# A change to a kernel

A Trainium2 kernel in raw Bass for eight cores. Each change is traced through the code before it is run; then its result is given, and at the end why.

## The inputs

From the reference program:

~~~python
kernel_name = 'mk_seq_preln_d1_jaxref_1024_ed2715'
def setup_inputs(seed: int = 0):
    np.random.seed(seed)
    _w = jnp.asarray
    def _L0_attn_setup():
        import jax, jax.numpy as jnp
        import numpy as np
        B, S, E, H = (2, 2048, 1024, 16)
        D = E // H
        key = jax.random.key(seed)
        ks = jax.random.split(key, 8)
        hidden_states = jax.random.normal(ks[0], (B, S, E), dtype=jnp.float32)
        Wq = jax.random.normal(ks[1], (E, E), dtype=jnp.float32) * 0.02
        Wk = jax.random.normal(ks[2], (E, E), dtype=jnp.float32) * 0.02
        Wv = jax.random.normal(ks[3], (E, E), dtype=jnp.float32) * 0.02
        bq = jnp.zeros((E,), jnp.float32)
        bk = jnp.zeros((E,), jnp.float32)
        bv = jnp.zeros((E,), jnp.float32)
        eye = jnp.eye(E, dtype=jnp.float32)
        Wfq = eye + jax.random.normal(ks[4], (E, E), dtype=jnp.float32) * 0.02
        Wfk = eye + jax.random.normal(ks[5], (E, E), dtype=jnp.float32) * 0.02
        bfq = jnp.zeros((E,), jnp.float32)
        bfk = jnp.zeros((E,), jnp.float32)
        return dict(hidden_states=hidden_states, Wq=Wq, bq=bq, Wk=Wk, bk=bk, Wv=Wv, bv=bv, Wfq=Wfq, bfq=bfq, Wfk=Wfk, bfk=bfk)
    _L0_attn_in = _L0_attn_setup()
    def _L0_ffn_setup():
        import jax, jax.numpy as jnp
        import numpy as np
        HIDDEN = 1024
        INNER = 4096
        def _weight_quant(w):
            scale = 1.0 / jnp.clip(jnp.mean(jnp.abs(w)), 1e-05)
            wq = jnp.clip(jnp.round(w * scale), -1.0, 1.0) / scale
            return w + jax.lax.stop_gradient(wq - w)
        def _act_quant(x):
            scale = 127.0 / jnp.clip(jnp.max(jnp.abs(x), axis=-1, keepdims=True), 1e-05)
            xq = jnp.clip(jnp.round(x * scale), -128.0, 127.0) / scale
            return x + jax.lax.stop_gradient(xq - x)
        def _bitlinear(x, w):
            return jnp.einsum('bsi,oi->bso', _act_quant(x), _weight_quant(w))
        key = jax.random.key(seed)
        k0, k1, k2, k3 = jax.random.split(key, 4)
        x = jax.random.normal(k0, (4, 2048, HIDDEN), dtype=jnp.float32)
        w_gate = jax.random.normal(k1, (INNER, HIDDEN), dtype=jnp.float32) / np.sqrt(HIDDEN)
        w_up = jax.random.normal(k2, (INNER, HIDDEN), dtype=jnp.float32) / np.sqrt(HIDDEN)
        w_down = jax.random.normal(k3, (HIDDEN, INNER), dtype=jnp.float32) / np.sqrt(INNER)
        return {'x': x, 'w_gate': w_gate, 'w_up': w_up, 'w_down': w_down}
    _L0_ffn_in = _L0_ffn_setup()
    _d = {
        "L0_attn_hidden_states": _L0_attn_in["hidden_states"],
        "L0_attn_Wq": _L0_attn_in["Wq"],
        "L0_attn_bq": _L0_attn_in["bq"],
        "L0_attn_Wk": _L0_attn_in["Wk"],
        "L0_attn_bk": _L0_attn_in["bk"],
        "L0_attn_Wv": _L0_attn_in["Wv"],
        "L0_attn_bv": _L0_attn_in["bv"],
        "L0_attn_Wfq": _L0_attn_in["Wfq"],
        "L0_attn_bfq": _L0_attn_in["bfq"],
        "L0_attn_Wfk": _L0_attn_in["Wfk"],
        "L0_attn_bfk": _L0_attn_in["bfk"],
        "L0_ffn_w_gate": _L0_ffn_in["w_gate"],
        "L0_ffn_w_up": _L0_ffn_in["w_up"],
        "L0_ffn_w_down": _L0_ffn_in["w_down"],
    }
    _x0 = _d["L0_attn_hidden_states"]
    _d["L0_attn_hidden_states"] = jax.random.normal(jax.random.fold_in(jax.random.key(seed), 1), (4, 4096, 1024), dtype=_x0.dtype)
    del _x0
    return _d
~~~

## The kernel

This version passes the check below. Parts that the changes do not touch are left out, as marked.

~~~python
import numpy as np
import ml_dtypes
import concourse.bass as bass
import concourse.mybir as mybir
from concourse.bass_utils import run_bass_kernel_spmd
from contextlib import ExitStack
F32 = mybir.dt.float32
F16 = mybir.dt.float16
BF16 = mybir.dt.bfloat16
I32 = mybir.dt.int32
F8 = mybir.dt.float8e4
AX = mybir.AxisListType.X
ALU = mybir.AluOpType
ACTF = mybir.ActivationFunctionType
bfd = ml_dtypes.bfloat16
D = 1024
CH = D // 128
DI = 4096
NPAIR = 8
PSTR = 130
EPS = 1e-5
TQ = 16
TKV = 32
NQ = TQ * 128
ROUND32 = 12582912.0
ROUND16 = 1536.0
DEFER = 5
NE = 8
NWST = 4
NWF = 3
NP1 = 0
NTAIL = 4
NRET = 3
NPRE = 3
LAG = 3
AD = 5
FD = 4
NXF = 6
class Queue:
    def __init__(self, e, sems):
        self.e, self.sems, self.met, self.held, self.n = e, sems, {}, None, 0
    def wait_ge(self, name, value):
        if value <= self.met.get(name, 0):
            return
        self.met[name] = value
        if self.held:
            self.e.wait_ge(*self.held)
        self.held = (self.sems[name], value)
    def put(self, inst, done=None, by=1):
        if self.held:
            inst.wait_op(self.held[0], self.held[1], "sem-ge")
            self.held = None
        if done:
            inst.then_inc(self.sems[done], by)
        return inst
    def tick(self, inst, own):
        self.put(inst, own)
        self.n += 1
        return self.n
    def after(self, own, n):
        self.wait_ge(own, n)
SEMS = """
# ... lines 63 to 72 left out
def build_nc():
    nc = bass.Bass("TRN2", target_bir_lowering=False,
                   dynamic_dma_scratch_size=1024)
    def ext(name, shape, dt=F32):
        return nc.dram_tensor(name, shape, dt, kind="ExternalInput")
# ... lines 78 to 84 left out
    y_out = nc.dram_tensor("y", [NQ, D], F32, kind="ExternalOutput")
    s_eq = nc.dram_tensor("s_eq", [TQ * D, 128], BF16, kind="Internal")
    s_aq = nc.dram_tensor("s_aq", [TQ * D, 128], BF16, kind="Internal")
    s_hq = nc.dram_tensor("s_hq", [TQ * DI, 128], BF16, kind="Internal")
    top = [1152]
    def region(size):
        top[0] += size
        assert top[0] <= 229344, top[0]
        return top[0] - size
    def sb(name, n, dt, off):
        return nc.alloc_sbuf_tensor_at(name, [128, n], dt, offset=off)
# ... lines 96 to 130 left out
    wcq = sb("wcq", CH * D, BF16, rWC)
# ... lines 132 to 146 left out
    NEQ = len(eqs)
    def eq_buf(t):
        return xT_of(TQ + t) if t > TQ - DEFER else eqs[t % NEQ]
# ... lines 150 to 164 left out
    kvs = sb("kvs", NPAIR * PSTR, BF16, rKV)
# ... lines 166 to 171 left out
    def hqT_at(t, c):
        if t % 3 < 2:
            b = (hqTa, hqTb)[t % 3]
        else:
            b, c = (hqTc, hqTd)[c // 16], c % 16
        return b, c * 128
    def turn(t):
        return t - 1 if t > 1 else 0
    def xf(t, a=0, b=D):
        if t == 1:
            return xone[:, a:b]
        s = turn(t) % NXF
        r = xr if s < 4 else xr2
        s = s % 4
        return r[:, s * D + a:s * D + b]
    def xh_of(i):
        return xhs[i % 2 if i < NE else 0]
    def xT_of(i):
        return xTs[i if i < NE else (i - NE) % 5]
    def vraw(i):
        return vra[:, i * D:(i + 1) * D] if i < 4 else vrb[i - 4][...]
    st = ExitStack()
    ps = st.enter_context(nc.psum_tensor("ps", [128, 4096], F32))
    S = {n: st.enter_context(nc.semaphore(n)) for n in SEMS}
    AB = [ps[:, 0:1024], ps[:, 1024:2048], ps[:, 3072:4096]]
    G = [ps[:, 0:512], ps[:, 512:1024]]
    U = [ps[:, 1024:1536], ps[:, 1536:2048]]
    T = ps[:, 2048:2560]
    Tb, Th = T.bitcast(BF16), T.bitcast(F16)
    KB = [ps[:, 2560:3072], ps[:, 3072:3584], ps[:, 3584:4096]]
    def bank4(i):
        return ps[:, 1024 * i:1024 * i + 512].bitcast(BF16)
    wnat3 = wnat[...].rearrange("p (j d) -> p j d", d=D)
    def rows(name, j, dst):
        return (name, j, w_in[name].ap()[j * 128:(j + 1) * 128, :],
                lambda s: s, dst[:, j * D:(j + 1) * D])
    def block(b, h):
        return ("wk", 2 * b + h,
                w_in["wk"].ap()[h * 512:(h + 1) * 512,
                                b * 256:(b + 1) * 256]
                .rearrange("(j p) c -> p j c", p=128),
                lambda s: s.rearrange("p (j c) -> p j c", c=256),
                wnat3[:, 4 * h:4 * h + 4, b * 256:(b + 1) * 256])
# ... lines 215 to 219 left out
    NC = len(pieces)
    NV = 24
    piece_no = {(c[0], c[1]): n for n, c in enumerate(pieces)}
    EARLY = (NV, NV + 1, NV + 2, NV + 4)
    def slot_of(n):
        return stage[:, (n % 8) * D:(n % 8 + 1) * D]
    def on_dve(n):
        return n >= 8 and (n % 2 == 0 if n < NV else n % 4 != 3)
    def cast_by(n):
        if n >= NV and n % 4 == 1:
            return "castp"
        return "castv" if on_dve(n) else "casta"
# ... lines 232 to 235 left out
    def cast_of(name, j):
        return cast_at[piece_no[name, j]]
    WI = [wg_in, wu_in, wd_in]
    def unit_src(w, u):
        if w < 2:
            c, h = u // 2, u % 2
            return WI[w].ap()[c * 128:(c + 1) * 128, h * 2048:(h + 1) * 2048]
        return wd_in.ap()[u * 256:(u + 1) * 256, :].rearrange(
            "(c p) i -> p c i", p=128)
    def unit_dst(w, u):
        return (wg8, wu8, wd8)[w][:, u * 2048:(u + 1) * 2048]
# ... lines 247 to 254 left out
    NA = len(units)
    units += [(1, 2, u) for u in range(NP1, 16)] + [(2, 2, u) for u in range(16)]
    unit_no = {k: n for n, k in enumerate(units)}
    NU = len(units)
    cq_slot = {5 + m: m for m in range(9)}
    slot_q = {i: i - TQ for i in range(TQ, TKV - DEFER)}
    late_q = list(range(TQ - DEFER, TQ))
# ... lines 262 to 291 left out
    for n, s in enumerate(wslot_of):
        if s is None:
            loaded[n] = (f"dR{units[n][1]}{units[n][2]}", 16)
        else:
            same = [m for m in range(n) if wslot_of[m] == s]
            prev_in_slot[n] = same[-1] if same else None
            loaded[n] = (f"dW{s}", 16 * len(same) + 16)
    last_x = max(m for m in range(NU) if wslot_of[m] == NWST - 1)
    last_w = max(unit_no[2, w, u] for w in range(2) for u in range(16))
    scaled = {n: sum(1 for m in range(n + 1) if units[m][0] == 2)
              for n in range(NU)}
    order_of_scale = {1: 1, 0: 2, 2: 3}
    def wslot(n):
        s = wslot_of[n]
        if s is None:
            k = units[n][2] - 16 + NRET
            return keep[units[n][1]][:, k * 2048:(k + 1) * 2048]
        return wst[:, s * 2048:(s + 1) * 2048]
    def start_unit(q, n):
        p_, w, u = units[n]
        dst = wslot(n)
        if w == 2:
            dst = dst.rearrange("p (c i) -> p c i", i=D)
        if wslot_of[n] is None:
            if w == 0:
                q.wait_ge("BK", 2)
            else:
                q.wait_ge(*cast_at[NC - 1])
                q.wait_ge(*cast_at[NC - 2])
                q.wait_ge(*cast_at[NC - 3])
        elif prev_in_slot[n] is not None:
            q.wait_ge("unit", prev_in_slot[n] + 1)
        q.put(q.e.dma_start(dst, unit_src(w, u)), loaded[n][0], 16)
    seq = [("V", i) for i in range(4, NE)] + [("CK", m) for m in range(CH)]
    seq += ["BK", ("K", 0), ("K", 1)]
    for i in range(TKV):
# ... lines 328 to 333 left out
        if i == TKV - 1:
            seq.append(("Q", late_q[0]))
        elif i:
            seq.append(("K", i + 1))
    seq.append(("Q", late_q[1]))
    seq.append(("Q", late_q[2]))
    bank_of = {k: n % 2 for n, k in enumerate(seq)}
    bank_of["Q", late_q[3]], bank_of["Q", late_q[4]] = 0, 2
    def raw_done(i):
        return ("VRv", 1) if i == 2 else ("VRa", i + 1 if i < 2 else i)
    def cke_done(m):
        return ("CKv" if m % 2 == 0 else "CKa", m // 2 + 1)
    def store_eq(q, t):
        q.put(q.e.dma_start(
            s_eq.ap()[t * D:(t + 1) * D, :].rearrange("(c n) k -> n c k", n=128),
            eq_buf(t)[...].rearrange("p (c k) -> p c k", k=128)),
            eqs_done(t)[0], 16)
    def x_done(i):
        return f"dX{i % 4}", 16 * (i // 4 + 1)
    def x2in_done(t):
        if t == 1:
            return "dXone", 16
        s, k = turn(t) % NXF, turn(t) // NXF
        return ((f"dX{s}", 16 * (8 + k + 1)) if s < 4 else
                (f"dF{s}", 16 * (k + 1)))
    def y_done(t):
        if t == 1:
            return "dYone", 16
        return f"dY{turn(t) % NXF}", 16 * (turn(t) // NXF + 1)
    def eqs_done(t):
        return f"dE{t % NEQ}", 16 * (t // NEQ + 1)
    def aq_done(t):
        return f"dB{t % 2}", 16 * ((t - AD) // 2 + 1)
    def eld_done(t):
        return f"dL{t % 2}", 16 * (t // 2 + 1)
    def ctx_bank(t, part):
        return KB[part] if t <= FD + 1 else (KB[0], T, KB[0])[part]
    def downs(t):
        return () if t < FD else range(FD - LAG + 1) if t == FD else (t - LAG,)
    lg1 = lg[:, D:2 * D]
    lq_at = {t: lg1 for t in range(TQ - DEFER + 1)}
# ... lines 375 to 378 left out
    def xsrc(i):
        t, src = (i, x_oth) if i < TQ else (i - TQ, x_own)
        return src.ap()[t * 128:(t + 1) * 128, :]
    def tensor(e):
        pe = Queue(e, S)
        free = [raw_done(0), raw_done(1), ("cm", 3)]
        t_free = [raw_done(2)]
        def product(key, lhs, rhs, freed, row=None):
            b = bank_of[key]
            pe.wait_ge(*free[b])
            free[b] = freed
            for h in range(2):
                if h == 1 and row:
                    xt(row)
                for c in range(CH):
                    pe.put(e.matmul(AB[b][:, 512 * h:512 * h + 512], lhs(c),
                                    rhs[:, c * D + 512 * h:c * D + 512 * h + 512],
                                    start=(c == 0), stop=(c == CH - 1)),
                           key[0] if h == 1 and c == CH - 1 else None)
        def x_lhs(i):
            x = xT_of(i)
            return lambda c: x[:, c * 128:c * 128 + 128]
        def col_lhs(m):
            return lambda c: wnat[:, c * D + m * 128:c * D + m * 128 + 128]
        def bias_sum(k, b):
            pe.wait_ge("bsum", CH * (k + 1))
            pe.wait_ge(*free[b])
            for h in range(2):
                pe.put(e.matmul(AB[b][:, 512 * h:512 * h + 512], ones[...],
                                bacc[:, 512 * h:512 * h + 512], start=True,
                                stop=True), "BK" if h else None)
        def transposes(i, out):
            pe.wait_ge("XH", i + 1)
            pe.wait_ge("ids", 16)
            for c in range(CH):
                pe.put(e.transpose(out[:, c * 128:(c + 1) * 128],
                                   xh_of(i)[:, c * 128:(c + 1) * 128], identb[...]),
                       "XT" if c == CH - 1 else None)
        def v4(i, j):
            pe.wait_ge("XTe", i + 1)
            pe.wait_ge(*cast_of("wvT", j))
            for h in range(2):
                pe.put(e.matmul(
                    ps[:, 1024 * i + 512 * h:1024 * i + 512 * h + 512],
                    xT_of(i)[:, j * 128:j * 128 + 128],
                    wv[:, j * D + 512 * h:j * D + 512 * h + 512],
                    start=(j == 0), stop=(j == CH - 1)),
                    "V" if h == 1 and j == CH - 1 else None)
        def xt(i):
            pe.wait_ge(*t_free[0])
            transposes(i, Tb)
            t_free[0] = ("XTe", i + 1)
        def kv(i):
            s = i % 2
            pe.wait_ge("VRv", 1)
            pe.wait_ge(*raw_done(3))
            pe.wait_ge("VC", i + 1)
            for pr in range(NPAIR):
                pe.put(e.matmul(
                    KB[pr // 3][:, PSTR * (pr % 3):PSTR * (pr % 3) + 129],
                    ek[:, s * D + pr * 128:s * D + pr * 128 + 128],
                    vst[:, s * 1040 + pr * PSTR:s * 1040 + pr * PSTR + 129],
                    start=(i == 0 and pr % 3 == 0),
                    stop=(i == TKV - 1 and pr in (2, 5, 7))),
                    "KV" if pr == NPAIR - 1 else None)
        def k_(i):
            pe.wait_ge("XTe", i + 1)
            pe.wait_ge(*cke_done(7))
            pe.wait_ge(*cke_done(6))
            product(("K", i), x_lhs(i), wck, ("TK", i + 1))
        def v_(i, row=None):
            pe.wait_ge("XTe", i + 1)
            product(("V", i), x_lhs(i), wv,
                    raw_done(i) if i < NE else ("VC", i + 1), row)
        def q_(t):
            pe.wait_ge("CQe", 8)
            product(("Q", t), x_lhs(TQ + t), wcq, ("TQ", t + 1))
        def mean(w):
            pe.wait_ge("msum", order_of_scale[w])
            pe.wait_ge(*t_free[0])
            pe.put(e.matmul(T[:, 0:1], ones[...], msum[:, w:w + 1], start=True,
                            stop=True), "MN")
            t_free[0] = ("mean", order_of_scale[w])
        x_in = [9.9, 12.9, 16.3, 21.1]
        w_in_at = [9.8, 11.4, 14.6, 16.2, 19.4, 21.0, 22.6, 24.2]
        order4 = [(x_in[i] - 1.4, i, -1) for i in range(4)]
        order4 += [(max(x_in[i], w_in_at[j]), i, j) for i in range(4)
                   for j in range(CH)]
        for _, i, j in sorted(order4):
            if j < 0:
                transposes(i, bank4(i))
            elif j < 6:
                v4(i, j)
        for i in (2, 0, 1, 3):
            v4(i, 6)
        v4(2, 7)
        v4(0, 7)
        v4(1, 7)
        xt(4)
        v4(3, 7)
        for i in range(4, NE):
            v_(i, i + 1 if i + 1 < NE else None)
        for m in range(CH):
            for j in (7, 6):
                pe.wait_ge(*cast_of("wfkT", j))
            for j in (2 * (m // 2), 2 * (m // 2) + 1):
                pe.wait_ge(*cast_of("wk", j))
            product(("CK", m), col_lhs(m), wfT, cke_done(m))
        bias_sum(0, bank_of["BK"])
        free[bank_of["BK"]] = ("BKe", 1)
        k_(0)
        k_(1)
        for i in range(TKV):
# ... lines 492 to 497 left out
            if i in cq_slot:
                m = cq_slot[i]
                if m < 8:
                    pe.wait_ge(*cast_of("wq", 7))
                    pe.wait_ge(*cast_of("wfqT", 7))
                    pe.wait_ge(*cast_of("wfqT", 6))
                    product(("CQ", m), col_lhs(m), wfT, ("CQe", m + 1))
                else:
                    bias_sum(1, bank_of["CQ", m])
# ... lines 507 to 509 left out
            if i == TKV - 1:
                q_(late_q[0])
            elif i:
                k_(i + 1)
            if i >= NE:
                kv(i)
            elif i:
                kv(i - 1)
            if NE <= i + 2 < TKV:
                xt(i + 2)
        q_(late_q[1])
        def ctx(t, part, bank):
            prs = range(3 * part, min(3 * part + 3, NPAIR))
            pe.wait_ge("kvsv", 1)
            pe.wait_ge("kvsa", 1)
            pe.wait_ge(*eld_done(t))
            for k, pr in enumerate(prs):
                pe.put(e.matmul(
                    bank[:, PSTR * k:PSTR * k + PSTR],
                    eld[t % 2][:, pr * 128:pr * 128 + 128],
                    kvs[:, pr * PSTR:pr * PSTR + PSTR],
                    start=(k == 0), stop=(pr in (2, 5, 7))),
                    "ctx" if pr in (2, 5, 7) else None)
        def aq_transposes(t):
            pe.wait_ge(*t_free[0])
            pe.wait_ge("idh", 16)
            pe.wait_ge("aq16", t + 1)
            for c in range(CH):
                pe.put(e.transpose(Th[:, c * 128:(c + 1) * 128],
                                   aq16[:, c * 128:(c + 1) * 128], identh[...]),
                       "AT" if c == CH - 1 else None)
            t_free[0] = ("aqT", t + 1)
        def down(t, h):
            if t:
                pe.wait_ge("y", 2 * (t - 1) + h + 1)
            else:
                pe.wait_ge("cm", 3 * (FD + 1) + 2 + h)
            for c in range(32):
                b, o = hqT_at(t, c)
                pe.wait_ge(f"dG{c // 16}{t % 3}", 16 * (t // 3 + 1))
                pe.wait_ge("unit", unit_no[2, 2, c // 2] + 1)
                pe.put(e.matmul(
                    KB[1 + h], b[:, o:o + 128],
                    wd8[:, c * D + 512 * h:c * D + 512 * h + 512],
                    start=(c == 0), stop=(c == 31)),
                    "down" if c == 31 else None)
        def half(t, oc, out, w8, done):
            a = aqT[:, (t % 2) * D:(t % 2 + 1) * D]
            for c in range(CH):
                pe.put(e.matmul(
                    out, a[:, c * 128:c * 128 + 128],
                    w8[:, c * DI + 512 * oc:c * DI + 512 * oc + 512],
                    start=(c == 0), stop=(c == CH - 1)),
                    done if c == CH - 1 else None)
        for p in range(3):
            ctx(0, p, KB[p])
        q_(late_q[2])
        q_(late_q[3])
        q_(late_q[4])
        aq_transposes(0)
        ctx(1, 0, KB[0])
        for t in range(TQ):
            if 0 < t <= FD:
                pe.wait_ge("cm", 3 * t + 3)
                for k in range(3):
                    ctx(t + 1, k, KB[k])
            for oc in range(8):
                b = oc % 2
                k = 8 * t + oc
                if k < 2:
                    pe.wait_ge("TQ", late_q[3] + 1)
                else:
                    pe.wait_ge("silu", k - 1)
                if t < AD:
                    pe.wait_ge("aqT", t + 1)
                else:
                    pe.wait_ge(*aq_done(t))
                pe.wait_ge("unit", last_w + 1)
                half(t, oc, G[b], wg8, "G")
                if t + 1 < AD and oc == 7:
                    aq_transposes(t + 1)
                if k < 2:
                    pe.wait_ge("TQ", late_q[2] + 1)
                else:
                    pe.wait_ge("h", k - 1)
                half(t, oc, U[b], wu8, "U")
                if t == 2 and oc == 0:
                    mean(2)
                if oc == 0 and (t == 0 or FD < t < TQ - 1):
                    if t == 0:
                        pe.wait_ge("TQ", late_q[4] + 1)
                        ctx(t + 1, 1, KB[1])
                        ctx(t + 1, 2, KB[2])
                    else:
                        pe.wait_ge("cm", 3 * t + 3)
                        ctx(t + 1, 0, KB[0])
                        pe.wait_ge(*t_free[0])
                        ctx(t + 1, 1, T)
                        t_free[0] = ("cm", 3 * (t + 1) + 2)
                if FD < t < TQ - 1 and oc == 1:
                    pe.wait_ge("cm", 3 * (t + 1) + 1)
                    ctx(t + 1, 2, KB[0])
            for d in downs(t):
                down(d, 0)
# ... lines 614 to 617 left out
    def sync(e):
        sp = Queue(e, S)
        def load(sem, out, in_):
            sp.put(e.dma_start(out, in_), sem, 16)
        def load_x(i):
            if i >= 4:
                sp.wait_ge("XH", i - 3)
            load(x_done(i)[0], xr[:, (i % 4) * D:(i % 4 + 1) * D], xsrc(i))
        def load_bias(n, dst):
            load(n, dst[...], b_in[n].ap().rearrange("(a d) -> a d", a=1)
                 .broadcast_to([128, D]))
        def load_piece(n):
            if n >= 8:
                sp.wait_ge(*cast_at[n - 8])
            load(f"dS{n % 8}", pieces[n][3](slot_of(n)), pieces[n][2])
# ... lines 633 to 655 left out
        def load_xf(t):
            k = turn(t)
            if t == 1:
                sp.wait_ge(*eqs_done(2 * NEQ - 3))
                sp.wait_ge(*eqs_done(2 * NEQ - 2))
            elif k < 4:
                sp.wait_ge("XH", TKV - 3 + k)
            elif k < NXF:
                sp.wait_ge("unit", last_x + 1)
            else:
                sp.wait_ge(*y_done(t - NXF if t > NXF + 1 else 0))
            load(x2in_done(t)[0], xf(t), xsrc(TQ + t))
        for i in range(TKV):
# ... lines 669 to 677 left out
            if 4 <= i < TKV - 4:
                load_x(i + 4)
            elif i >= TKV - 4:
                load_xf(i + 4 - TKV)
            for n in slot_units[i]:
                if n > 4 and wslot_of[n] is not None:
                    start_unit(sp, n)
        def load_eld(t):
            if t >= 2:
                sp.wait_ge("ctx", 3 * (t - 2) + 3)
            elif t == 1:
                sp.wait_ge("KV", TKV)
            sp.wait_ge(*eqs_done(t))
            sp.put(e.dma_start(eld[t % 2][...],
                               s_eq.ap()[t * D:(t + 1) * D, :], transpose=True),
                   eld_done(t)[0], 16)
        def store_y(t):
            sp.wait_ge("y", 2 * t + 2)
            sp.put(e.dma_start(y_out.ap()[t * 128:(t + 1) * 128, :], xf(t)),
                   y_done(t)[0], 16)
        def aq_move(t):
# ... lines 699 to 707 left out
            sp.put(e.dma_start(aqT[:, s * D:(s + 1) * D],
                               s_aq.ap()[t * D:(t + 1) * D, :], transpose=True),
                   aq_done(t)[0], 16)
        def hq_rows(t, h):
            o = t * DI + 2048 * h
            return s_hq.ap()[o:o + 2048, :]
        def hq_out(t):
            for h in range(2):
                sp.wait_ge("hq", 4 * t + 2 * h + 2)
                sp.put(e.dma_start(
                    hq_rows(t, h).rearrange("(c n) k -> n c k", n=128),
                    hqs[:, 2048 * h:2048 * h + 2048].rearrange(
                        "p (c k) -> p c k", k=128)), f"dH{h}", 16)
        def hq_back(t):
            for h in range(2):
                if t >= 3:
                    sp.wait_ge("down", 2 * (t - 3) + 2)
                if t == 2 and h == 0:
                    sp.wait_ge(*y_done(1))
                sp.wait_ge("Q", TQ)
                sp.wait_ge("EQ", TQ - 1)
                for k in range(NEQ):
                    sp.wait_ge(*eqs_done(TQ - 1 - k))
                sp.wait_ge(f"dH{h}", 16 * (t + 1))
                b, o = hqT_at(t, 16 * h)
                sp.put(e.dma_start(b[:, o:o + 2048], hq_rows(t, h),
                                   transpose=True), f"dG{h}{t % 3}", 16)
        load_eld(0)
        for n in range(NA, NA + NWF):
            start_unit(sp, n)
        load_eld(1)
        load_xf(4)
        load_xf(5)
        for t in range(TQ):
            if t + 2 < TQ:
                load_eld(t + 2)
            if t == 0:
                for k in late_q[1:]:
                    sp.wait_ge("EQ", k + 1)
                    store_eq(sp, k)
            if t == FD:
                hq_back(1)
            if t:
                hq_out(t - 1)
            if t == FD - 1:
                hq_back(0)
            for d in downs(t - 1):
                store_y(d)
            if t == 2:
                load_xf(NXF)
            if NXF < t + 2 < TQ:
                load_xf(t + 2)
            if t == FD + 1:
                hq_back(2)
            if t > FD:
                hq_back(t - 2)
            if AD <= t + 1 < TQ:
                aq_move(t + 1)
        hq_back(TQ - 2)
        hq_out(TQ - 1)
        hq_back(TQ - 1)
        for t in range(TQ - 1 - LAG, TQ):
            store_y(t)
# ... lines 771 to 773 left out
    def vector(e):
        v = Queue(e, S)
        def cast(n):
            name, j, _, view, out = pieces[n]
            v.wait_ge(f"dS{n % 8}", 16 * (n // 8 + 1))
            if n >= NV:
                v.wait_ge("BK", 1)
            v.put(e.tensor_copy(out, view(slot_of(n))), "castv")
        def stats(i):
            s = i % 4
            v.wait_ge(*x_done(i))
            for h in range(2):
                k = v.tick(e.bn_stats(
                    bnst[:, s * 12 + 6 * h:s * 12 + 6 * h + 6],
                    xr[:, s * D + 512 * h:s * D + 512 * h + 512]), "dve")
            v.after("dve", k)
            v.put(e.bn_aggr(mv[:, 2 * s:2 * s + 2],
                            bnst[:, s * 12:s * 12 + 12]), "mv")
        def x_hat(i):
            s = i % 4
            v.wait_ge("r", i + 1)
            if i >= NE:
                v.wait_ge("XT", i)
            elif i >= 2:
                v.wait_ge("XT", i - 1)
            v.put(e.tensor_scalar(
                xh_of(i)[...], xr[:, s * D:(s + 1) * D], mv[:, 2 * s:2 * s + 1],
                rr[:, s:s + 1], op0=ALU.subtract, op1=ALU.mult), "XH")
        def xt_out(i):
            v.wait_ge("XT", i + 1)
            v.put(e.tensor_copy(xT_of(i)[...], bank4(i) if i < 4 else Tb), "XTe")
        def tk(i):
            v.wait_ge("K", i + 1)
            v.wait_ge("BKe", 1)
            if i:
                v.wait_ge("EK", i)
            v.put(e.tensor_tensor(lg[:, 0:D], AB[bank_of["K", i]], bkc[...],
                                  op=ALU.add), "TK")
            v.wait_ge("TK", i + 1)
            v.put(e.reduce_max(nm[:, i % 2:i % 2 + 1], lg[:, 0:D], axis=AX,
                               negate=True), "MK")
        def tq(t):
            v.wait_ge("Q", t + 1)
            v.wait_ge("CQe", 9)
            if 0 < t <= TQ - DEFER:
                v.wait_ge("EQ", t)
            elif t == late_q[1]:
                v.wait_ge("EK", TKV)
            elif t == late_q[3]:
                v.wait_ge("EQ", late_q[0] + 1)
            v.put(e.tensor_tensor(lq_at[t], AB[bank_of["Q", t]], bqc[...],
                                  op=ALU.add), "TQ")
        def mq(t):
            v.wait_ge("TQ", t + 1)
            if t >= 6:
                v.wait_ge("EQ", t - 5)
            v.put(e.reduce_max(nm[:, 2 + t % 6:3 + t % 6], lq_at[t], axis=AX,
                               negate=True), "MQ")
        def cke(m):
            v.wait_ge("CK", m + 1)
            v.put(e.tensor_copy(wck[:, m * D:(m + 1) * D],
                                AB[bank_of["CK", m]]), "CKv")
        def cqe(m):
            b = AB[bank_of["CQ", m]]
            if m < 8:
                v.wait_ge("CQ", m + 1)
                v.wait_ge("VE", m // 2 + 1)
                v.put(e.tensor_copy(wcq[:, m * D:(m + 1) * D], b), "CQe")
            else:
                v.wait_ge("BK", 2)
                v.wait_ge("bfq", 16)
                v.put(e.tensor_tensor(bqc[...], bqc[...], b, op=ALU.add), "CQe")
        def mean1(w):
            v.wait_ge("unit", unit_no[1, w, 15] + 1)
            v.put(e.reduce_sum(msum[:, w:w + 1], absc[:, 16 * w:16 * w + 16],
                               axis=AX), "msum")
        def mean2(w):
            v.wait_ge("MN", order_of_scale[w])
            v.put(e.tensor_scalar(
                msum[:, 12 + w:13 + w], T[:, 0:1], 1.0 / (D * DI), EPS,
                op0=ALU.mult, op1=ALU.max), "mean")
            v.wait_ge("mean", order_of_scale[w])
            v.put(e.reciprocal(msum[:, 4 + w:5 + w], msum[:, 12 + w:13 + w]),
                  "scale")
            v.put(e.tensor_scalar(
                msum[:, 8 + w:9 + w], msum[:, 12 + w:13 + w],
                1.0 / 127.0 if w < 2 else 1.0, None, op0=ALU.mult), "deq")
# ... lines 861 to 873 left out
        def rz_(i):
            v.wait_ge("EK", i + 1)
            v.put(e.reciprocal(rz[:, i % 2:i % 2 + 1], zk[:, i % 2:i % 2 + 1]),
                  "rz")
        v.put(e.memset(ones[...], 1.0), "memset")
        v.put(e.memset(cst[:, 0:1], EPS), "memset")
        v.put(e.memset(cst[:, 1:2], -ROUND32), "memset")
        v.put(e.memset(kvs[...], 0.0), "memset")
        stats(0)
        x_hat(0)
# ... lines 884 to 960 left out
        pv = KB[0][:, 0:3 * PSTR].rearrange("p (c k) -> p c k", k=PSTR)
        kv = kvs[:, 0:3 * PSTR].rearrange("p (c k) -> p c k", k=PSTR)
        for h in range(2):
            p0 = 64 * h
# ... lines 965 to 969 left out
        mq(late_q[0])
        tq(late_q[1])
        def ctx(t, part, bank):
            npr = 3 if part < 2 else 2
            r = rden[:, 6 * part:6 * part + 2 * npr]
            pv = bank[:, 0:npr * PSTR].rearrange("p (c k) -> p c k", k=PSTR)
            o = tmp[:, 384 * part:384 * part + npr * 128]
            x2 = xf(t, 384 * part, 384 * part + npr * 128)
            n = 3 * t + part + 1
            v.wait_ge("ctx", n)
            v.put(e.reciprocal(r.rearrange("p (c k) -> p c k", k=2),
                               pv[:, :, 128:130]), "rden")
            v.wait_ge("rden", n)
            v.put(e.tensor_tensor(
                o.rearrange("p (c h k) -> p c h k", h=2, k=64),
                pv[:, :, 0:128].rearrange("p c (h k) -> p c h k", k=64),
                r.rearrange("p (c h k) -> p c h k", h=2, k=1)
                .broadcast_to([128, npr, 2, 64]), op=ALU.mult), "cm")
            v.wait_ge("cm", n)
            v.wait_ge("xb", t + 1)
            v.put(e.tensor_tensor(x2, x2, o, op=ALU.add), "x2")
        def ln2a(t):
            x2 = xf(t)
            v.wait_ge("x2", 3 * t + 3)
            for h in range(2):
                k = v.tick(e.bn_stats(bn2[:, 6 * h:6 * h + 6],
                                      x2[:, 512 * h:512 * h + 512]), "dve")
            v.after("dve", k)
            v.put(e.bn_aggr(mv2[...], bn2[...]), "mv2")
            v.wait_ge("mv2", t + 1)
            if t:
                v.wait_ge("aq16", t)
            v.put(e.tensor_scalar(tmp[...], x2, mv2[:, 0:1], None,
                                  op0=ALU.subtract), "xc")
# ... lines 1004 to 1028 left out
        def ln2c(t):
            s = 8 * (t % 2)
            v.wait_ge("xc", t + 1)
            k = v.tick(e.tensor_reduce(l2[:, s + 1:s + 2], tmp[...], axis=AX,
                                       op=ALU.max, apply_absolute_value=True),
                       "dve")
            v.after("dve", k)
            if t:
                v.wait_ge("r2", t)
            else:
                v.wait_ge("r2a", 1)
            v.put(e.tensor_scalar(
                l2[:, s + 2:s + 3], l2[:, s + 1:s + 2], l2[:, s:s + 1], EPS,
                op0=ALU.mult, op1=ALU.max), "mxr")
            v.wait_ge("mxr", t + 1)
            k = v.tick(e.reciprocal(l2[:, s + 3:s + 4], l2[:, s + 2:s + 3]),
                       "dve")
            v.after("dve", k)
            v.put(e.tensor_scalar(
                l2[:, s + 4:s + 5], l2[:, s + 3:s + 4], l2[:, s:s + 1], 127.0,
                op0=ALU.mult, op1=ALU.mult), "f2")
            v.wait_ge("deq", 2)
            for k in range(2):
                v.put(e.tensor_scalar(
                    l2[:, s + 5 + k:s + 6 + k], l2[:, s + 2:s + 3],
                    msum[:, 8 + k:9 + k], None, op0=ALU.mult), "sgu")
        def aqt(t):
            s = t % 2
            v.wait_ge("AT", t + 1)
            v.put(e.tensor_scalar(aqT[:, s * D:(s + 1) * D], Th, -ROUND16, None,
                                  op0=ALU.add), "aqT")
        def aq_row(t):
            v.wait_ge("aq16", t + 1)
            v.put(e.tensor_scalar(aq16[...].bitcast(BF16), aq16[...], -ROUND16,
                                  None, op0=ALU.add), "aqb")
        for p in range(3):
            ctx(0, p, KB[p])
        ln2a(0)
        ln2c(0)
        tq(late_q[2])
        tq(late_q[3])
        mq(late_q[1])
        aqt(0)
        mq(late_q[2])
        tq(late_q[4])
        mq(late_q[3])
        mq(late_q[4])
        def y_(t, h):
            x2 = xf(t, 512 * h, 512 * h + 512)
            d = 8 * (t % 8)
            if h == 0:
                v.wait_ge("hc", t + 1)
                v.wait_ge("deq", 3)
                k = v.tick(e.tensor_scalar(
                    hsc[:, d + 3:d + 4], hsc[:, d + 1:d + 2], msum[:, 10:11],
                    None, op0=ALU.mult), "dve")
                v.after("dve", k)
            v.wait_ge("down", 2 * t + h + 1)
            v.put(e.scalar_tensor_tensor(
                x2, KB[1 + h], hsc[:, d + 3:d + 4], x2, op0=ALU.mult,
                op1=ALU.add), "y")
        def h_(t, oc):
# ... lines 1091 to 1095 left out
            if t:
                v.wait_ge("hq", 4 * (t - 1) + k + 1)
            elif k > 1:
                v.wait_ge("EQ", late_q[2 * k - 2] + 1)
            v.put(e.scalar_tensor_tensor(
# ... lines 1101 to 1103 left out
            if oc % 2:
                v.wait_ge("h", n)
                v.put(e.tensor_reduce(
                    hmx[:, s2 + k:s2 + k + 1], hmid[:, D * k:D * k + D],
                    axis=AX, op=ALU.max, apply_absolute_value=True), "hmx")
        def h_scale(t):
            s, s2 = 8 * (t % 8), 4 * (t % 2)
            v.wait_ge("hmx", 4 * t + 4)
            k = v.tick(e.tensor_reduce(hsc[:, s:s + 1], hmx[:, s2:s2 + 4],
                                       axis=AX, op=ALU.max), "dve")
            v.after("dve", k)
            v.put(e.tensor_scalar(hsc[:, s + 1:s + 2], hsc[:, s:s + 1], EPS,
                                  1.0 / 127.0, op0=ALU.max, op1=ALU.mult), "hc")
            v.wait_ge("hc", t + 1)
            v.put(e.reciprocal(hsc[:, s + 2:s + 3], hsc[:, s + 1:s + 2]), "hs")
        for t in range(TQ):
            if 0 < t <= FD:
                for k in range(3):
                    ctx(t + 1, k, ctx_bank(t + 1, k))
            for oc in range(8):
# ... lines 1124 to 1126 left out
                if t + 1 < TQ:
                    if oc == 0 and not 0 < t <= FD:
                        ctx(t + 1, 0, ctx_bank(t + 1, 0))
                        ctx(t + 1, 1, ctx_bank(t + 1, 1))
                    if oc == 1 and not 0 < t <= FD:
                        ctx(t + 1, 2, ctx_bank(t + 1, 2))
                    if oc == 2:
# ... lines 1134 to 1138 left out
                    if oc == 6 and t + 1 < AD:
                        aqt(t + 1)
                    elif oc == 6:
                        aq_row(t + 1)
            h_scale(t)
# ... lines 1144 to 1151 left out
    def scalar(e):
        a = Queue(e, S)
        last_junk = [0]
        def rstd(i):
            s = i % 4
            a.wait_ge("memset", 4)
            a.wait_ge("mv", i + 1)
            k = a.tick(e.activation(lnv[:, s:s + 1], mv[:, 2 * s + 1:2 * s + 2],
                                    ACTF.Ln, bias=cst[:, 0:1], scale=1.0), "act")
            a.after("act", k)
            a.put(e.activation(rr[:, s:s + 1], lnv[:, s:s + 1], ACTF.Exp,
                               bias=0.0, scale=-0.5), "r")
        def cast(n):
            name, j, _, view, out = pieces[n]
            a.wait_ge(f"dS{n % 8}", 16 * (n // 8 + 1))
            if n >= NV:
                a.wait_ge("BK", 1)
            a.put(e.activation(out, view(slot_of(n)), ACTF.Copy, bias=0.0,
                               scale=1.0), "casta")
        def v_raw(i):
            b = (ps[:, 1024 * i:1024 * i + 1024] if i < 4 else
                 AB[bank_of["V", i]])
            a.wait_ge("V", i + 2 if i < 2 else i + 1)
            a.put(e.activation(vraw(i), b, ACTF.Copy, bias=0.0, scale=1.0),
                  "VRa")
        def cke(m):
            a.wait_ge("CK", m + 1)
            a.put(e.activation(wck[:, m * D:(m + 1) * D], AB[bank_of["CK", m]],
                               ACTF.Copy, bias=0.0, scale=1.0), "CKa")
# ... lines 1181 to 1239 left out
        def ek_(i):
            a.wait_ge("MK", i + 1)
            if i >= 2:
                a.wait_ge("KV", i - 1)
            a.put(e.activation(
                ek[:, (i % 2) * D:(i % 2 + 1) * D], lg[:, 0:D], ACTF.Exp,
                bias=nm[:, i % 2:i % 2 + 1], scale=1.0,
                accum_out=zk[:, i % 2:i % 2 + 1]), "EK")
        def ve(i):
            s = i % 2
            b = vraw(i) if i < NE else AB[bank_of["V", i]]
            o = vst[:, s * 1040:(s + 1) * 1040].rearrange(
                "p (c k) -> p c k", k=PSTR)
            if i < NE:
                a.wait_ge(*raw_done(i))
            else:
                a.wait_ge("V", i + 1)
            if i >= 2:
                a.wait_ge("KV", i - 1)
            a.wait_ge("rz", i + 1)
            a.put(e.activation(
                o[:, :, 0:128], b.rearrange("p (c k) -> p c k", k=128),
                ACTF.Copy, bias=0.0, scale=rz[:, s:s + 1]), "VE")
            a.put(e.activation(
                o[:, :, 128:129],
                rz[:, s:s + 1].rearrange("p (c k) -> p c k", c=1)
                .broadcast_to([128, NPAIR, 1]), ACTF.Copy, bias=0.0,
                scale=1.0), "VC")
# ... lines 1268 to 1276 left out
                bias=nm[:, 2 + t % 6:3 + t % 6], scale=1.0), "EQ")
            if t <= TQ - DEFER:
                a.wait_ge("EQ", t + 1)
                store_eq(a, t)
        def tail_unit(k):
            unit(NA + k)
            start_unit(a, NA + k + NWF)
        ek_(0)
        ve(0)
        ek_(1)
        for i in range(TKV):
            us = slot_units[i]
            if i:
                ve(i)
            for w in (1, 0):
                if i == (14, 7)[w]:
                    for u in kept:
                        start_unit(a, unit_no[1, w, u])
            if i < 4:
                for n in range(NV + 4 * i, NV + 4 * i + 4):
                    if cast_by(n) == "casta":
                        cast(n)
            for n in us[0:1]:
                unit(n)
            if NE <= i + 3 < TKV:
                rstd(i + 3)
            if i in slot_q:
                eq_(slot_q[i])
            for n in us[1:2]:
                unit(n)
            if 0 < i < TKV - 1:
# ... lines 1308 to 1313 left out
        for b in (1, 2):
            npr = 3 if b < 2 else 2
            pv = KB[b][:, 0:npr * PSTR].rearrange("p (c k) -> p c k", k=PSTR)
            kv = kvs[:, 3 * b * PSTR:(3 * b + npr) * PSTR].rearrange(
                "p (c k) -> p c k", k=PSTR)
            for h in range(2):
# ... lines 1320 to 1336 left out
        def aq(t):
            s = 8 * (t % 2)
            a.wait_ge("f2", t + 1)
            if t > AD:
                a.wait_ge("dA", 16 * (t - AD))
            elif t:
                a.wait_ge("AT", t)
            a.put(e.activation(aq16[...], tmp[...], ACTF.Copy, bias=ROUND16,
                               scale=l2[:, s + 4:s + 5]), "aq16")
# ... lines 1346 to 1349 left out
        def silu_(t, oc):
            s, n = 8 * (t % 2), 8 * t + oc + 1
            a.wait_ge("sgu", 2 * t + 1)
            if n > 2:
                a.wait_ge("h", n - 2)
            elif n == 2:
                a.wait_ge(*eqs_done(late_q[0]))
            else:
# ... lines 1358 to 1362 left out
        def hq_(t, g):
            if t:
                a.wait_ge(f"dH{g // 2}", 16 * t)
            else:
                a.wait_ge("EQ", TQ - 1)
            a.wait_ge("hr", 4 * t + g + 1)
            a.put(e.activation(
                hqs[:, g * D:(g + 1) * D], hmid[:, g * D:(g + 1) * D],
                ACTF.Copy, bias=-ROUND32, scale=1.0), "hq")
        for t in range(TQ):
            us = ffn_units.get(t, {})
            for oc in range(8):
                if 0 < t <= FD and oc < 2:
                    hq_(t - 1, 2 * oc)
                    silu_(t, oc)
# ... lines 1378 to 1382 left out
                if oc in us:
                    unit(us[oc])
                    if us[oc] + NWF < NU:
                        start_unit(a, us[oc] + NWF)
            if t >= FD:
                for g in range(4):
                    hq_(t, g)
    def gpsimd(e):
        g = Queue(e, S)
        def unit(n):
            p_, w, u = units[n]
            if p_ == 1:
                return
            b = wslot(n)
            if wslot_of[n] is None:
                g.wait_ge("unit", unit_no[1, w, u] + 1)
            else:
                g.wait_ge(*loaded[n])
            g.wait_ge("scale", order_of_scale[w])
            g.put(e.tensor_scalar(b, b, msum[:, 4 + w:5 + w], ROUND32,
                                  op0=ALU.mult, op1=ALU.add), "usc")
        def x_bias(t):
            g.wait_ge("bv", 16)
            g.wait_ge(*x2in_done(t))
            g.put(e.tensor_tensor(xf(t), xf(t), bvb[...], op=ALU.add), "xb")
        def h_round(t, k):
            o = hmid[:, k * D:(k + 1) * D]
            s = 8 * (t % 8) + 2
            g.wait_ge("hs", t + 1)
            g.put(e.tensor_scalar(o, o, hsc[:, s:s + 1], ROUND32, op0=ALU.mult,
                                  op1=ALU.add), "hr")
        def cast(n):
            name, j, _, view, out = pieces[n]
            g.wait_ge(f"dS{n % 8}", 16 * (n // 8 + 1))
            g.wait_ge("BK", 1)
            g.put(e.tensor_copy(out, view(slot_of(n))), "castp")
# ... lines 1419 to 1444 left out
def _layouts(inputs):
    def f32(n):
        return np.asarray(inputs[n], np.float32)
    hs = f32("L0_attn_hidden_states")
    B, S, _ = hs.shape
# ... lines 1450 to 1475 left out
def kernel(**inputs):
    nc = build_nc()
    res = run_bass_kernel_spmd(nc, _layouts(inputs), core_ids=list(range(8)))
    B, S, E = inputs["L0_attn_hidden_states"].shape
    out = np.empty((B, S, E), np.float32)
    half = S // 2
    for c in range(2 * B):
        b, h = c // 2, c % 2
        out[b, h * half:(h + 1) * half] = res.results[c]["y"]
    return out
~~~

## The check

Each version is built for the chip and then run in the instruction-level simulator with its race detector on. The run must end, and the outputs must be finite and agree with the reference within bounds. A version can fail by a data race, a semaphore race, a deadlock, NaN or inf, wrong values, a read of memory that it has not written, or a refusal by the build. The simulator fills memory that was never written with NaN and refuses most reads of bytes that still belong to an earlier tile. The race detector takes semaphore waits and drains, with what follows from them, as order. Queue order serves between TensorE's matmuls and transposes, except in the row-tile case below; on another engine it does not order a compute instruction's write after an earlier compute instruction's read, whatever the distance. It also counts as data races, when nothing orders them, two engines on one PSUM bank and 32-partition quadrant, reads included; two matmuls from different row tiles of one tiling mode into one bank and quadrant; and two Pool instructions in which different Q7 cores both read or both write the same 16 partitions, the cores being counted from each operand's start partition. A wait on an engine's compute instruction covers its earlier compute instructions. Most reads of SBUF or PSUM bytes last written under another tensor's name are refused, padding included.

## Change 1, to the kernel above

~~~diff
--- before.py
+++ after.py
@@ -348,6 +348,10 @@
             s_eq.ap()[t * D:(t + 1) * D, :].rearrange("(c n) k -> n c k", n=128),
             eq_buf(t)[...].rearrange("p (c k) -> p c k", k=128)),
             eqs_done(t)[0], 16)
+    def back_done(t, h):
+        return f"dG{h}{t % 3}", 16 * (t // 3 + (4 if t % 3 < 2 else 1))
+    def tq_done(t):
+        return "TQ", {late_q[2]: late_q[3], late_q[3]: late_q[2]}.get(t, t) + 1
     def x_done(i):
         return f"dX{i % 4}", 16 * (i // 4 + 1)
     def x2in_done(t):
@@ -424,6 +428,11 @@
                     wv[:, j * D + 512 * h:j * D + 512 * h + 512],
                     start=(j == 0), stop=(j == CH - 1)),
                     "V" if h == 1 and j == CH - 1 else None)
+        def warm(n):
+            pe.wait_ge("memset", 4)
+            for _ in range(n):
+                pe.put(e.matmul(KB[2], kvs[:, 0:128], kvs[:, 0:512],
+                                start=True, stop=True))
         def xt(i):
             pe.wait_ge(*t_free[0])
             transposes(i, Tb)
@@ -452,25 +461,30 @@
                     raw_done(i) if i < NE else ("VC", i + 1), row)
         def q_(t):
             pe.wait_ge("CQe", 8)
-            product(("Q", t), x_lhs(TQ + t), wcq, ("TQ", t + 1))
+            product(("Q", t), x_lhs(TQ + t), wcq, tq_done(t))
         def mean(w):
             pe.wait_ge("msum", order_of_scale[w])
             pe.wait_ge(*t_free[0])
             pe.put(e.matmul(T[:, 0:1], ones[...], msum[:, w:w + 1], start=True,
                             stop=True), "MN")
             t_free[0] = ("mean", order_of_scale[w])
-        x_in = [9.9, 12.9, 16.3, 21.1]
-        w_in_at = [9.8, 11.4, 14.6, 16.2, 19.4, 21.0, 22.6, 24.2]
-        order4 = [(x_in[i] - 1.4, i, -1) for i in range(4)]
-        order4 += [(max(x_in[i], w_in_at[j]), i, j) for i in range(4)
-                   for j in range(CH)]
-        for _, i, j in sorted(order4):
-            if j < 0:
-                transposes(i, bank4(i))
-            elif j < 6:
+        warm(12)
+        transposes(0, bank4(0))
+        warm(8)
+        v4(0, 0)
+        transposes(1, bank4(1))
+        for i, j in ((0, 1), (1, 0), (1, 1), (0, 2), (1, 2)):
+            v4(i, j)
+        transposes(2, bank4(2))
+        for i, j in ((0, 3), (1, 3), (2, 0), (2, 1), (2, 2), (2, 3),
+                     (0, 4), (1, 4), (2, 4)):
+            v4(i, j)
+        transposes(3, bank4(3))
+        for j in range(5):
+            v4(3, j)
+        for j in (5, 6):
+            for i in (2, 0, 1, 3):
                 v4(i, j)
-        for i in (2, 0, 1, 3):
-            v4(i, 6)
         v4(2, 7)
         v4(0, 7)
         v4(1, 7)
@@ -546,7 +560,7 @@
                 pe.wait_ge("cm", 3 * (FD + 1) + 2 + h)
             for c in range(32):
                 b, o = hqT_at(t, c)
-                pe.wait_ge(f"dG{c // 16}{t % 3}", 16 * (t // 3 + 1))
+                pe.wait_ge(*back_done(t, c // 16))
                 pe.wait_ge("unit", unit_no[2, 2, c // 2] + 1)
                 pe.put(e.matmul(
                     KB[1 + h], b[:, o:o + 128],
@@ -577,7 +591,7 @@
                 b = oc % 2
                 k = 8 * t + oc
                 if k < 2:
-                    pe.wait_ge("TQ", late_q[3] + 1)
+                    pe.wait_ge(*tq_done(late_q[3]))
                 else:
                     pe.wait_ge("silu", k - 1)
                 if t < AD:
@@ -589,7 +603,7 @@
                 if t + 1 < AD and oc == 7:
                     aq_transposes(t + 1)
                 if k < 2:
-                    pe.wait_ge("TQ", late_q[2] + 1)
+                    pe.wait_ge(*tq_done(late_q[2]))
                 else:
                     pe.wait_ge("h", k - 1)
                 half(t, oc, U[b], wu8, "U")
@@ -730,8 +744,15 @@
                     sp.wait_ge(*eqs_done(TQ - 1 - k))
                 sp.wait_ge(f"dH{h}", 16 * (t + 1))
                 b, o = hqT_at(t, 16 * h)
-                sp.put(e.dma_start(b[:, o:o + 2048], hq_rows(t, h),
-                                   transpose=True), f"dG{h}{t % 3}", 16)
+                n = 4 if t < 2 else 1
+                r = 2048 // n
+                for k in range(n):
+                    if t < 2:
+                        sp.wait_ge("G", 8 * (t + FD - 1) + 3 * h + k + 1)
+                    sp.put(e.dma_start(
+                        b[:, o + r * k:o + r * k + r],
+                        hq_rows(t, h)[r * k:r * k + r, :], transpose=True),
+                        back_done(t, h)[0], 16)
         load_eld(0)
         for n in range(NA, NA + NWF):
             start_unit(sp, n)
@@ -745,12 +766,10 @@
                 for k in late_q[1:]:
                     sp.wait_ge("EQ", k + 1)
                     store_eq(sp, k)
-            if t == FD:
-                hq_back(1)
             if t:
                 hq_out(t - 1)
-            if t == FD - 1:
-                hq_back(0)
+            if FD - 1 <= t <= FD:
+                hq_back(t - FD + 1)
             for d in downs(t - 1):
                 store_y(d)
             if t == 2:
@@ -824,7 +843,7 @@
             v.put(e.tensor_tensor(lq_at[t], AB[bank_of["Q", t]], bqc[...],
                                   op=ALU.add), "TQ")
         def mq(t):
-            v.wait_ge("TQ", t + 1)
+            v.wait_ge(*tq_done(t))
             if t >= 6:
                 v.wait_ge("EQ", t - 5)
             v.put(e.reduce_max(nm[:, 2 + t % 6:3 + t % 6], lq_at[t], axis=AX,
@@ -1065,10 +1084,10 @@
             ctx(0, p, KB[p])
         ln2a(0)
         ln2c(0)
+        tq(late_q[3])
+        aqt(0)
         tq(late_q[2])
-        tq(late_q[3])
         mq(late_q[1])
-        aqt(0)
         mq(late_q[2])
         tq(late_q[4])
         mq(late_q[3])
@@ -1289,7 +1308,7 @@
             if i:
                 ve(i)
             for w in (1, 0):
-                if i == (14, 7)[w]:
+                if i == (14, 4)[w]:
                     for u in kept:
                         start_unit(a, unit_no[1, w, u])
             if i < 4:
~~~

### Trace

1. Hunks in order.
 - New helpers `back_done` (semaphores `dG{h}{t%3}`) and `tq_done` (`TQ`, tiles 13 and 14 swapped).
 - New `warm(n)`: matmuls of `kvs` into `KB[2]`.
 - `q_` frees its bank by `tq_done`.
 - The sorted start list becomes an explicit list with `warm(12)` and `warm(8)`.
 - `down` waits on `back_done`; the first G and U products wait on `tq_done`.
 - `hq_back` splits each half of tiles 0 and 1 into four transposes, each behind a `G` count; `hq_back(1)` moves behind `hq_out(3)`.
 - `mq` waits on `tq_done`; vector order becomes tq 14, aqt 0, tq 13, mq 12.
 - Scalar starts the kept units of w = 1 at i = 4 instead of 7.

2. `warm` operands. `kvs` is BF16 [128, 1040]; `kvs[:, 0:128]` and `kvs[:, 0:512]` lie inside it. The output is 512 fp32 columns, ps columns 3584 to 4095, which is bank 7 exactly. Are the bytes written first? `v.put(e.memset(kvs[...], 0.0), "memset")` is the fourth memset, and `pe.wait_ge("memset", 4)` needs all four. These are the first vector instructions, with no wait on TensorE, so the wait is met. Values are zero.

3. Bank 7 afterwards. `v4(3, j)` writes columns 3072 to 4095, banks 6 and 7, and its j = 0 matmul has `start=True`, which clears bank 7's bits and overwrites. `bank4(0)` is bank 0 and `bank4(3)` is bank 6. The writers in bank 7 are all TensorE with full-height operands, so queue order serves. The first foreign reader is `v_raw(3)`, behind `V`. Later writes to `kvs` follow the whole KV phase, behind later TensorE counts. Closed.

4. Start order. The old sort gives T0, v00, v01, T1, v10, v11, v02, v12, T2, v03, v13, v20 to v23, v04, v14, v24, T3, then the j = 5 group and row 3. The new list moves T1 before v01 and, after T3, puts v30 to v34 before the j = 5 group. Could a cycle arise? T1 waits `XH` 2, and `x_hat(1)` waits only `r` 2. A v4 product signals only at j = 7, so nothing before that can wait on v01. Transposes keep the order 0, 1, 2, 3, so the `XT` counts hold, and `v4(i, .)` still waits `XTe` i+1 before overwriting `bank4(i)`. Each (i, j) with j = 0 to 6 occurs once: row 0 has 0, 1, 2, 3, 4 and then 5, 6; row 3 has 0 to 4 and then 5, 6. The j = 7 order 2, 0, 1, 3 is unchanged, so `raw_done` holds.

5. `TQ` counts. `late_q` is 11 to 15. Vector's increments now come for 12 (13th), 14 (14th), 13 (15th), 15 (16th). `tq_done(14)` is 14 and `tq_done(13)` is 15; the others are t+1. G reuses AB[0], banks 0 and 1, which `bank_of` gives to Q 14; it waits 14. U reuses banks 2 and 3; it waits 15. Q 13 must then sit in AB[1], and Q 12 in AB[0], by alternation. `q_(14)` waits bank 0's earlier entry, `TQ` 13, which vector issues before tq(14). `q_(15)` uses AB[2] behind `cm` 3. No product waits on a later vector instruction.

6. Vector reorder. tq(14) waits `Q` 15, which needs q 13 and q 14 on TensorE; neither needs tq 13 or 14. Its wait on `EQ` 12 was there before and still guards `lg1`. mq(13) waits 15 and mq(14) waits 14, already met; mq order 12, 13, 14, 15 keeps the `MQ` counts. U cannot touch banks 2 and 3 while tq(13) reads them, by the wait of 15.

7. Can aqt(0) before mq(12) deadlock? aqt(0) waits `AT` 1; `aq_transposes(0)` waits `aq16` 1; scalar's aq(0) waits `f2` 1 from `ln2c(0)`, earlier on vector. A cycle would need scalar to run `eq_` of tile 12 before aq(0). The lines that order those calls are left out (1320 to 1336, 1346 to 1349). No printed line shows that order, so no finding.

8. `back_done` values. t = 0: four DMAs of 16 give 64, and 16·(0+4) is 64. t = 3: one more gives 80, and 16·(1+4) is 80. t = 1 gives 64 and t = 4 gives 80. t = 2 gives 16 and t = 5 gives 32. t = 15 (slot 0) is 16·(5+4) = 144 = 64 + 5·16. Could another DMA fill the 64? `hq_back(3)` waits `down` 2, after both down halves of tile 0, which waited for 64. Four DMAs share one semaphore, a case where the Trainium skill's DMA page warns that intermediate values mean little, but the only waits name the full sum.

9. Split addresses. r = 512; chunk k reads 512 rows of 128 and writes [128, 512] at `o + 512k`. That is the same mapping as one 2048-row transpose, where column equals row. All crossbar transposes seen are issued from SP, one stream, so the skill's corruption case is not met.

10. `G` waits. Tile 0 waits 25 to 28 for h = 0 and 28 to 31 for h = 1; tile 1 waits 33 to 36 and 36 to 39. TensorE reaches 31 at t = 3, oc = 6, and 39 at t = 4, oc = 6. Does TensorE need anything SP issues later? At t = 3 it needs eld 4, issued in SP's t = 2; at t = 4 eld 5, issued first in SP's t = 3. `aqT` comes from TensorE transposes for t < 5, and `aq_move(5)` serves t = 5. Scalar's `hq_(3)` waits `dH` 48, from `hq_out(2)`, which precedes `hq_back(0)`. `down(0)` and `down(1)` come after the oc loop of t = 4. No cycle.

11. `hq_out(3)` now precedes `hq_back(1)`. It writes tile 3's rows of `s_hq`, disjoint from tile 1's. Can `dH` 32 be met by other increments? Scalar waits `dH` 16·t before writing `hqs`, so successive `hq_out` DMAs are serialised. `hq_out(3)` waits for scalar's `hq_(3)`, which needs none of tile 1's return. Closed.

12. Kept units at i = 4. `start_unit` for w = 1 waits for the last three casts, by scalar (39), vector (38) and Pool (37) if NC is 40. Scalar's own casts end at i = 3. Scalar has issued ek up to 4, taking the left-out lines to issue ek i+1, and would block before ek 5. Must vector finish cast 38 without it? TensorE's CQ 0 at i = 5 waits for the last casts before `k_(6)`, so cast 38 must precede tk(6) anyway. Whether it also precedes `rz_(5)`, which waits `EK` 6, is in left-out vector lines; scalar's own casts sit at `i < 4`. The destination `keep` is guarded by the cast waits, which point to the staging slots; its region is left out. If it also overlaid data read in slots 4 to 6, three slots would matter, but nothing printed says so.

13. Weighing. No printed line yields a fault. The riskiest new accesses are the split transposes, closed by `back_done` reaching 64 and 80 exactly, and the early U product, closed by `TQ` 15. What remains is unseen ordering on scalar and vector, where a hang would be the likeliest failure. The forecast is that it passes.

Verdict before the run: it passes the check (chance of passing: 80 in 100).

### Result

The version passed the check. It also gave the right result on a Trainium2 chip.

## Why change 1 passed

A near version failed with a data race:

~~~text
RaceCondition: Single-core race (core 0)
READ(hmid_79) without proper synchronization with prior op WRITE(hmid_79) which is DVE instruction #366, but this READ is only synchronized with DVE instructions through #364.
Prior Instruction I-5943 : DVE TensorTensor out=[dt.float32@hmid_79_set+2048:[[4096, 128], [1, 1024]]] in=[dt.float32@ps_set+1024:[[4096, 128], [1, 1024]], dt.float32@bqc_112_set:[[1024, 128], [1, 1024]]] op=AluOpType.add  update:S[TQ]++1
Current Instruction I-5945 : DVE TensorReduce wait:S[TQ]>=14 out=[dt.float32@nm_53_set+3:[[8, 128], [1, 1]]] in=[dt.float32@hmid_79_set+2048:[[4096, 128], [1, 1024]]] op=AluOpType.max axis=AxisListType.X negate=True  update:S[MQ]++1
~~~

From that version to this one:

~~~diff
--- before.py
+++ after.py
@@ -351,4 +351,6 @@
     def back_done(t, h):
         return f"dG{h}{t % 3}", 16 * (t // 3 + (4 if t % 3 < 2 else 1))
+    def tq_done(t):
+        return "TQ", {late_q[2]: late_q[3], late_q[3]: late_q[2]}.get(t, t) + 1
     def x_done(i):
         return f"dX{i % 4}", 16 * (i // 4 + 1)
@@ -460,5 +462,5 @@
         def q_(t):
             pe.wait_ge("CQe", 8)
-            product(("Q", t), x_lhs(TQ + t), wcq, ("TQ", t + 1))
+            product(("Q", t), x_lhs(TQ + t), wcq, tq_done(t))
         def mean(w):
             pe.wait_ge("msum", order_of_scale[w])
@@ -590,5 +592,5 @@
                 k = 8 * t + oc
                 if k < 2:
-                    pe.wait_ge("TQ", late_q[3] + 1)
+                    pe.wait_ge(*tq_done(late_q[3]))
                 else:
                     pe.wait_ge("silu", k - 1)
@@ -602,5 +604,5 @@
                     aq_transposes(t + 1)
                 if k < 2:
-                    pe.wait_ge("TQ", late_q[2] + 1)
+                    pe.wait_ge(*tq_done(late_q[2]))
                 else:
                     pe.wait_ge("h", k - 1)
@@ -842,5 +844,5 @@
                                   op=ALU.add), "TQ")
         def mq(t):
-            v.wait_ge("TQ", t + 1)
+            v.wait_ge(*tq_done(t))
             if t >= 6:
                 v.wait_ge("EQ", t - 5)
~~~

The place most easily broken is the vector reorder. `tq(late_q[3])` now precedes `tq(late_q[2])`, so the 14th `TQ` increment belongs to tile 14 and the 15th to tile 13. A wait meant for tile 13 now needs 15 and one meant for tile 14 needs only 14, and `tq_done` gives these counts.

The near version kept `v.wait_ge("TQ", t + 1)` in `mq`. The message's read, I-5945, waits `S[TQ]>=14` and writes column 3 of `nm`, which is `2 + t % 6` for t = 13. That count is already reached by tile 14's add, so the read is ordered only through DVE #364, likely tq(14), while its data come from I-5943, #366, the add from PSUM column 1024 (`AB[1]`), tile 13.

The rule is the VectorE page's: same-engine program order does not make a read after write safe without a semaphore. That page measured that one intervening VectorE instruction removes the stale read, but the detector takes only semaphore waits and drains as order here, so mq(12) between the two does not count. `v.wait_ge(*tq_done(t))` restores the wait at 15.

The near version's U wait, `late_q[2] + 1` = 14, is too small a count for PSUM banks 2 and 3, which tq(13) reads, but it made no second race: the G wait before it on TensorE, `late_q[3] + 1` = 15, already covered tq(13). In this version `tq_done(late_q[3])` lowers the G wait to 14, so the U wait of 15 from `tq_done(late_q[2])` is needed. This version passed the simulator and gave the right result on a chip.

The trace in hindsight. The forecast was right. Step 5 decided it by recounting the `TQ` order and proving the U wait of 15; step 6 gave `mq` the right values. Step 6's "already met" holds for mq(14)'s 14 but is false if it is read to cover mq(13)'s 15: tq(13) is two instructions ahead with only mq(12) between, and issue order is not completion, so that wait does the ordering the near version lacked. The counts in steps 8 and 10 recount correctly: 64, 80, 144, and `G` 25 to 31 and 33 to 39. Steps 7 and 12 rested on left-out lines, as did the buffer in step 6's "guards `lg1`", since `lq_at` for tiles past 11 is left out. The pass settles the open doubts of steps 7 and 12 for this program.

To carry over. When two producers that share one counting semaphore are swapped on an engine, remap the count in every wait on it, including waits on the same engine, because VectorE program order alone does not make its own read after write safe.
